# Embedding gather, three pairwise-interaction layers over 39 fields, and a top MLP

A Trainium2 kernel in raw Bass, and a series of changes to it. Each change is traced through the code, then its result is given.

The kernel processes 1024 samples as 32 chunks of 32, four chunks to a group, and pipelines three interaction layers so that one step works on layer 0 of chunk s+2, layer 1 of chunk s+1 and layer 2 of chunk s. GpSimd gathers embeddings, the tensor engine transposes them, and the scalar engine stores them to DRAM, from which the sync engine reloads `lx`, `ly`, `xa` and the hidden maps `hb`. The vector engine forms elementwise products: plain ones go into the four-slot ring `zp`, and split ones into two-slot rings that the scalar and vector engines divide into a high and a low part. The tensor engine multiplies the products by weights into four PSUM accumulators, which the scalar engine evacuates, and a three-layer MLP runs once per group. Counting semaphores order the engines; `plain_no`, `split_no` and `acc_no` give each product or accumulator its running number, and unrolled edge steps surround one hardware loop over the groups.

## The inputs

The reference program's inputs, by name, type and shape:

~~~text
dense_ctx: float32 [1024, 16]
ids: int32 [1024, 39]
tbl_0: float32 [1000, 16]
tbl_1: float32 [1000, 16]
tbl_2: float32 [1250, 16]
tbl_3: float32 [125000, 16]
tbl_4: float32 [1000, 16]
tbl_5: float32 [125000, 16]
tbl_6: float32 [12500, 16]
tbl_7: float32 [1250, 16]
tbl_8: float32 [125000, 16]
tbl_9: float32 [1000, 16]
tbl_10: float32 [1250, 16]
tbl_11: float32 [12500, 16]
tbl_12: float32 [12500, 16]
tbl_13: float32 [125000, 16]
tbl_14: float32 [12500, 16]
tbl_15: float32 [12500, 16]
tbl_16: float32 [1250, 16]
tbl_17: float32 [1250, 16]
tbl_18: float32 [1000, 16]
tbl_19: float32 [1250, 16]
tbl_20: float32 [12500, 16]
tbl_21: float32 [12500, 16]
tbl_22: float32 [1250, 16]
tbl_23: float32 [12500, 16]
tbl_24: float32 [1250, 16]
tbl_25: float32 [1000, 16]
tbl_26: float32 [1000, 16]
tbl_27: float32 [125000, 16]
tbl_28: float32 [125000, 16]
tbl_29: float32 [125000, 16]
tbl_30: float32 [1000, 16]
tbl_31: float32 [12500, 16]
tbl_32: float32 [125000, 16]
tbl_33: float32 [12500, 16]
tbl_34: float32 [1250, 16]
tbl_35: float32 [125000, 16]
tbl_36: float32 [12500, 16]
tbl_37: float32 [125000, 16]
tbl_38: float32 [1250, 16]
W_top1: float32 [272, 512]
b_top1: float32 [512]
W_top2: float32 [512, 256]
b_top2: float32 [256]
W_top3: float32 [256, 1]
L0_rec_W0: float32 [1521, 128]
L0_rec_W1: float32 [2496, 128]
L0_rec_W2: float32 [2496, 128]
L0_rec_b0: float32 [128]
L0_rec_b1: float32 [128]
L0_rec_b2: float32 [128]
~~~

## The kernel

This version passes the check below.

~~~python
from contextlib import ExitStack
import numpy as np
import concourse.bass as bass
from concourse import mybir
F32 = mybir.dt.float32
F32R = mybir.dt.float32r
I32 = mybir.dt.int32
U32 = mybir.dt.uint32
ALU = mybir.AluOpType
ACT = mybir.ActivationFunctionType
AX = mybir.AxisListType
P = 128
FIELDS = 39
FP = 40
D = 16
BATCH = 1024
GROUPS = BATCH // P
K = 4
CHUNKS = GROUPS * K
B = P // K
N = D * B
E = P // B
GATHERS = FP // E
HALF = GATHERS // 2 * D
S = 128
H = 64
QI, QN = 5, 8
RJ, RN = 4, 16
PAIR_TILES = QI * RJ
ROT, ROWS0 = 3, 3 * FP
FAR = 23
TILES0 = (4, 3)
AGAIN = 25
M1, M2 = 512, 256
T1, T2 = M1 // P, M2 // P
DENSE = 16
SPLIT_OPS = ((0,), (0, 1), (0, 1))
PLAIN_OPS = ((1,), (2, 3, 4), (2, 3, 4))
ORDER = ((1, 0), (2, 0, 3, 1, 4), (2, 0, 3, 1, 4))
PLAIN_RING, SPLIT_RING, ACC_RING = 4, 2, 4
SPLIT_TILE = (0, 4, 12)
SPLIT_TILES = 20
class Chunk:
    def __init__(self, g, k, first=None):
        self.g, self.k = g, k
        self.c = K * g + k
        self.edge = self.c if isinstance(self.c, int) else None
        self.like = Chunk(first, k) if first is not None else self
def count_before(sizes, layer, chunk):
    a, b, c = sizes
    step = chunk.c + layer - 2
    if chunk.edge is None or 0 <= chunk.edge + layer - 2 <= CHUNKS - 3:
        return 2 * a + b + (a + b + c) * step + (0, a, a + b)[layer]
    if step < 0:
        return (step + 2) * a + (0, a, 0)[layer]
    full = 2 * a + b + (a + b + c) * (CHUNKS - 2)
    return full + (step - (CHUNKS - 2)) * (b + c) + (0, 0, b if step == CHUNKS - 2 else 0)[layer]
def plain_no(layer, chunk, op):
    return count_before([len(x) for x in PLAIN_OPS], layer, chunk) + PLAIN_OPS[layer].index(op)
def split_no(layer, chunk, op):
    return count_before([len(x) for x in SPLIT_OPS], layer, chunk) + SPLIT_OPS[layer].index(op)
def acc_no(layer, chunk):
    return count_before([1, 1, 1], layer, chunk)
def build(nc, io):
    ctx = ExitStack()
    with ctx:
        def sb(name, shape, dt=F32):
            return ctx.enter_context(nc.sbuf_tensor(name, shape, dt))
        def ps(name, shape):
            return ctx.enter_context(nc.psum_tensor(name, shape, F32))
        def sem(name):
            return ctx.enter_context(nc.semaphore(name))
        x_rows = nc.dram_tensor("x_rows", (GROUPS, K, FP + AGAIN, N), F32).ap()
        h_rows = [nc.dram_tensor(f"h{n}_rows", (GROUPS, K, H, N), F32).ap() for n in (1, 2)]
        wp0 = sb("wp0", [ROWS0, TILES0[1], S])
        wp12 = [sb(f"wp{n}", [P, RJ * len(PLAIN_OPS[n]), S]) for n in (1, 2)]
        ws = sb("ws", [P, 2, SPLIT_TILES, S], F32R)
        wt1 = sb("wt1", [P, 2, M1])
        wt1d = sb("wt1d", [DENSE, M1])
        wt2 = sb("wt2", [P, T1, M2])
        wt3 = sb("wt3", [P, T2])
        bias = sb("bias", [P, 3])
        bt1 = sb("bt1", [P, T1])
        bt2 = sb("bt2", [P, T2])
        dense_y = sb("dense_y", [33, BATCH])
        dense = dense_y[0:DENSE, :]
        y = dense_y[32:33, :]
        ident = sb("ident", [P, P])
        ids = sb("ids", [P, K, GATHERS], I32)
        table_start = sb("table_start", [P, GATHERS], I32)
        index = sb("index", [P, K, GATHERS], I32)
        xg = sb("xg", [P, K, GATHERS, D])
        xt = sb("xt", [HALF, 2, 2, E, B])
        lx = sb("lx", [ROWS0, 2, N])
        ly = sb("ly", [ROWS0, 4, N])
        xa = sb("xa", [P, 2, QI, N])
        hb = [sb(f"hb{n}", [P, RJ, N]) for n in (1, 2)]
        zp = sb("zp", [P, PLAIN_RING, 4, N])
        zs = sb("zs", [P, SPLIT_RING, 4, N])
        zh = sb("zh", [P, SPLIT_RING, 4, N], F32R)
        zl = sb("zl", [P, SPLIT_RING, 4, N], F32R)
        hst = sb("hst", [P, N])
        r01 = sb("r01", [P, K, N])
        r2 = sb("r2", [P, K, N])
        sum01 = sb("sum01", [P, K, B])
        sum2 = sb("sum2", [P, K, B])
        h1 = sb("h1", [P, T1, P])
        h2 = sb("h2", [P, T2, P])
        acc = [ps(f"acc{k}", [P, N]) for k in range(ACC_RING)]
        xt_ps = [ps(f"xt_ps{i}", [P, 2, P]) for i in range(2)]
        h1_ps = ps("h1_ps", [P, T1, P])
        h2_ps = ps("h2_ps", [P, 4, P])
        w_loaded = sem("w_loaded")
        wp_loaded = sem("wp_loaded")
        small_loaded = sem("small_loaded")
        w0_folded = sem("w0_folded")
        w_high = sem("w_high")
        w_low = sem("w_low")
        ident_zeroed = sem("ident_zeroed")
        ident_made = sem("ident_made")
        ids_loaded = sem("ids_loaded")
        starts_loaded = sem("starts_loaded")
        index_ready = sem("index_ready")
        gathered = [sem(f"gathered{k}") for k in range(K)]
        x_transposed = sem("x_transposed")
        xt_copied = sem("xt_copied")
        x_stored = [sem(f"x_stored{i}") for i in range(2)]
        l0_loaded = [sem(f"l0_loaded{i}") for i in range(2)]
        xa_loaded = [sem(f"xa_loaded{i}") for i in range(2)]
        hb_loaded = [sem(f"hb{n}_loaded") for n in (1, 2)]
        plain_ready = sem("plain_ready")
        plain_used = sem("plain_used")
        split_product = sem("split_product")
        high_ready = sem("high_ready")
        split_ready = sem("split_ready")
        split_used = sem("split_used")
        acc_copied = sem("acc_copied")
        h_copied = sem("h_copied")
        h_stored = [sem(f"h{n}_stored") for n in (1, 2)]
        r01_summed = sem("r01_summed")
        r2_summed = sem("r2_summed")
        mlp1_done = sem("mlp1_done")
        h1_ready = sem("h1_ready")
        mlp2_done = sem("mlp2_done")
        h2_ready = sem("h2_ready")
        mlp3_done = sem("mlp3_done")
        y_ready = sem("y_ready")
        y_stored = sem("y_stored")
        block = ctx.enter_context(nc.Block())
        def loop_chunk(g, j):
            return Chunk(g + j // K, j % K, j // K)
        def loop_step(g, j):
            return [loop_chunk(g, j + ahead) for ahead in (2, 1, 0)]
        def edge_chunk(c):
            return Chunk(c // K, c % K) if 0 <= c < CHUNKS else None
        def edge_step(c):
            return [edge_chunk(x) for x in (c + 2, c + 1, c)]
        AFTER_LOOP = range(K * (GROUPS - 1) + 1, CHUNKS)
        def window(view, steps):
            return bass.AP(view.tensor, view.offset, steps)
        SMALL = [(wt1, "wt1"), (wt1d, "wt1d"), (wt2, "wt2"), (wt3, "wt3"), (bias, "bias"), (bt1, "bt1"),
                 (bt2, "bt2"), (dense, "dense")]
        def flat(ap):
            return ap.rearrange("p a s -> p (a s)")
        STORES = 4
        def l0_operands(x):
            return (r2[0:ROWS0, 0:2, :], hb[1][0:ROWS0]) if x.edge == 1 else (lx[:], ly[:])
        def hb_of(layer, x):
            return hb[0] if x.edge == CHUNKS - 1 else hb[layer - 1]
        raw = [zp[0:ROWS0, 2, 0, 0:4 * S], flat(zp[:, 0])[:, 0:8 * S], flat(zp[:, 1])[:, 0:8 * S]]
        w0b = flat(zp[0:ROWS0, 3])[:, 0:7 * S]
        @block.sync
        def _(sp):
            sp.dma_start(raw[0], flat(io["w0a"][:, 0:4])).then_inc(w_loaded, 16)
            sp.dma_start(flat(wp0[:]), flat(io["w0a"][:, 4:7])).then_inc(w_loaded, 16)
            sp.dma_start(w0b, flat(io["w0b"])).then_inc(w_loaded, 16)
            for n in (1, 2):
                sp.dma_start(raw[n], flat(io[f"w{n}"][:, 0:8])).then_inc(w_loaded, 16)
                sp.dma_start(wp12[n - 1][:], io[f"w{n}"][:, 8:]).then_inc(wp_loaded, 16)
            for dst, name in SMALL:
                sp.dma_start(dst[:] if dst is not dense else dst, io[name]).then_inc(small_loaded, 16)
            def load_l0(x):
                sp.wait_ge(x_stored[x.k % 2], STORES * 16 * (2 * x.g + x.k // 2 + 1))
                lx, ly = l0_operands(x)
                for c in range(ROT):
                    sp.dma_start(lx[FP * c:FP * (c + 1)],
                                 window(x_rows[x.g, x.k], [[N, FP], [FAR * N, 2], [1, N]])).then_inc(l0_loaded[x.k % 2], 16)
                    sp.dma_start(ly[FP * c:FP * (c + 1)],
                                 window(x_rows[x.g, x.k, c:c + 1], [[N, FP], [ROT * N, 4], [1, N]])
                                 ).then_inc(l0_loaded[x.k % 2], 16)
            def load_xa(x, i):
                sp.dma_start(xa[:, x.k % 2, i], window(x_rows[x.g, x.k, i:i + 1], [[0, RN], [QI * N, QN], [1, N]])
                             ).then_inc(xa_loaded[x.k % 2], 16)
            def load_hb(layer, x):
                sp.wait_ge(h_stored[layer - 1], 16 * (x.c + 1))
                sp.dma_start(hb_of(layer, x)[:], window(h_rows[layer - 1][x.g, x.k],
                                                      [[RJ * N, RN], [0, QN], [1, RJ * N]])
                             ).then_inc(hb_loaded[layer - 1], 16)
            def used(layer, x, op):
                sp.wait_ge(plain_ready, plain_no(layer, x, op) + 1)
            def step(now, after):
                x0, x1, x2 = now
                n0, n1, n2 = after
                if n0:
                    used(0, x0, 1)
                    load_l0(n0)
                if n1:
                    used(1, x1, QI - 1)
                    load_hb(1, n1)
                    for op, free in ((2, (0, 2)), (3, (1, 3)), (4, (4,))):
                        if x2:
                            used(2, x2, op)
                        for i in free:
                            load_xa(n1, i)
                if n2:
                    if x2 and n2.edge != CHUNKS - 1:
                        used(2, x2, QI - 1)
                    elif n2.edge == CHUNKS - 1:
                        used(1, x1, QI - 1)
                    load_hb(2, n2)
            c0, c1 = Chunk(0, 0), Chunk(0, 1)
            load_l0(c0)
            for i in range(QI):
                load_xa(c0, i)
            load_l0(c1)
            load_hb(1, c0)
            step(edge_step(-1), edge_step(0))
            step(edge_step(0), edge_step(1))
            with sp.Fori(0, GROUPS - 1) as g:
                for j in range(1, K + 1):
                    step(loop_step(g, j), loop_step(g, j + 1))
            for c in AFTER_LOOP:
                step(edge_step(c), edge_step(c + 1))
        @block.gpsimd
        def _(pool):
            def load_ids(g):
                pool.dma_start(ids[:], io["ids"][g]).then_inc(ids_loaded, 16)
            def make_index():
                nc.gpsimd.tensor_tensor(index[:], ids[:], table_start[:].unsqueeze(1).to_broadcast([P, K, GATHERS]),
                                        ALU.add).then_inc(index_ready, 1)
            def gather():
                for k in range(K):
                    for m in range(GATHERS):
                        nc.gpsimd.indirect_dma_start(
                            xg[:, k, m, :], None, io["table"],
                            bass.IndirectOffsetOnAxis(index[:, k, m:m + 1].bitcast(U32), 0)
                        ).then_inc(gathered[k], 16)
            load_ids(0)
            pool.dma_start(table_start[:], io["table_start"]).then_inc(starts_loaded, 16)
            nc.gpsimd.memset(ident[:], 0.0).then_inc(ident_zeroed, 1)
            pool.wait_ge(ident_zeroed, 1)
            nc.gpsimd.affine_select(out=ident[:], in_=ident[:], compare_op=ALU.not_equal, fill=1.0, base=0,
                                    pattern=[[-1, P]], channel_multiplier=1).then_inc(ident_made, 1)
            pool.wait_ge(starts_loaded, 16)
            pool.wait_ge(ids_loaded, 16)
            make_index()
            pool.wait_ge(index_ready, 1)
            with pool.Fori(0, GROUPS - 1) as g:
                gather()
                load_ids(g + 1)
                for k in range(K):
                    pool.wait_ge(gathered[k], 16 * GATHERS * (g + 1))
                pool.wait_ge(ids_loaded, 16 * (g + 2))
                make_index()
                pool.wait_ge(index_ready, g + 2)
                pool.wait_ge(x_transposed, K * (g + 1))
            gather()
        @block.vector
        def _(dve):
            dve.wait_ge(w_loaded, 16 * 5)
            nc.vector.tensor_tensor(raw[0], raw[0], w0b[:, 0:4 * S], ALU.add).then_inc(w0_folded, 1)
            nc.vector.tensor_tensor(flat(wp0[:]), flat(wp0[:]), w0b[:, 4 * S:], ALU.add).then_inc(w0_folded, 1)
            for layer in range(3):
                rows = ROWS0 if layer == 0 else P
                tiles = slice(SPLIT_TILE[layer], SPLIT_TILE[layer] + (4 if layer == 0 else 8))
                dve.wait_ge(w_high, layer + 1)
                nc.vector.tensor_tensor(flat(ws[0:rows, 1, tiles]), raw[layer],
                                        flat(ws[0:rows, 0, tiles]).bitcast(F32), ALU.subtract).then_inc(w_low, 1)
            dve.wait_ge(w_low, 3)
            def operands(layer, x, op):
                if layer == 0:
                    tiles = TILES0[op]
                    lx, ly = l0_operands(x)
                    return (lx[:, op:op + 1, :].to_broadcast([ROWS0, tiles, N]), ly[:, 4 - tiles:4, :])
                return xa[:, x.k % 2, op:op + 1, :].to_broadcast([P, RJ, N]), hb_of(layer, x)[:]
            def z_slot(ring, n, layer, tiles=4):
                return ring[0:ROWS0 if layer == 0 else P, n, 0:tiles, :]
            def plain(layer, x, op):
                n = plain_no(layer, x, op)
                if x.edge is None or n >= PLAIN_RING:
                    dve.wait_ge(plain_used, n - PLAIN_RING + 1)
                a, b = operands(layer, x, op)
                out = z_slot(zp, plain_no(layer, x.like, op) % PLAIN_RING, layer, TILES0[1] if layer == 0 else 4)
                nc.vector.tensor_tensor(out, a, b, ALU.mult).then_inc(plain_ready, 1)
            def split(layer, x, op):
                n = split_no(layer, x, op)
                if x.edge is None or n >= SPLIT_RING:
                    dve.wait_ge(split_ready, n - SPLIT_RING + 1)
                a, b = operands(layer, x, op)
                out = z_slot(zs, split_no(layer, x.like, op) % SPLIT_RING, layer)
                nc.vector.tensor_tensor(out, a, b, ALU.mult).then_inc(split_product, 1)
            def low(layer, x, op):
                n = split_no(layer, x.like, op) % SPLIT_RING
                dve.wait_ge(high_ready, split_no(layer, x, op) + 1)
                nc.vector.tensor_tensor(z_slot(zl, n, layer), z_slot(zs, n, layer),
                                        z_slot(zh, n, layer).bitcast(F32), ALU.subtract).then_inc(split_ready, 1)
            def sum_positions(out, r, x, count, done):
                chunks = slice(x.k + 1 - count, x.k + 1)
                nc.vector.tensor_reduce(out[:, chunks], r[:, chunks].rearrange("p k (d b) -> p k b d", b=B), AX.X,
                                        ALU.add).then_inc(done, 1)
            def pair01(x):
                dve.wait_ge(acc_copied, acc_no(1, x) + 1)
                sum_positions(sum01, r01, x, 2, r01_summed)
            def sum_last2(x, count=2):
                dve.wait_ge(acc_copied, acc_no(2, x) + 1)
                sum_positions(sum2, r2, x, count, r2_summed)
            def step(now, odd=False, before2=None):
                x0, x1, x2 = now
                if x0:
                    dve.wait_ge(l0_loaded[x0.k % 2], 16 * 2 * ROT * (2 * x0.g + x0.k // 2 + 1))
                    split(0, x0, 0)
                    plain(0, x0, 1)
                if x1:
                    dve.wait_ge(xa_loaded[x1.k % 2], 16 * QI * (2 * x1.g + x1.k // 2 + 1))
                    dve.wait_ge(hb_loaded[0], 16 * (x1.c + 1))
                    split(1, x1, 0)
                if x0:
                    low(0, x0, 0)
                if odd:
                    pair01(x2)
                if x1:
                    plain(1, x1, 2)
                    split(1, x1, 1)
                    low(1, x1, 0)
                    plain(1, x1, 3)
                    low(1, x1, 1)
                    if before2 and not odd:
                        sum_last2(before2)
                    plain(1, x1, 4)
                if x2:
                    dve.wait_ge(hb_loaded[1], 16 * (x2.c + 1))
                    split(2, x2, 0)
                    plain(2, x2, 2)
                    split(2, x2, 1)
                    low(2, x2, 0)
                    plain(2, x2, 3)
                    low(2, x2, 1)
                    plain(2, x2, 4)
            for c in (-2, -1, 0):
                step(edge_step(c))
            with dve.Fori(0, GROUPS - 1) as g:
                for j in range(1, K + 1):
                    step(loop_step(g, j), odd=j % 2 == 1, before2=loop_chunk(g, j - 1))
            for c in AFTER_LOOP:
                step(edge_step(c), odd=c % 2 == 1, before2=edge_chunk(c - 1))
            for c in (CHUNKS - 2, CHUNKS - 1):
                sum_last2(edge_chunk(c), 1)
        @block.tensor
        def _(pe):
            def transpose(x):
                pe.wait_ge(gathered[x.k], 16 * GATHERS * (x.g + 1))
                if x.edge is None or x.edge >= 2:
                    pe.wait_ge(xt_copied, x.c - 1)
                columns = xg[:, x.k].rearrange("p m d -> p (m d)")
                for half in range(2):
                    last = nc.tensor.transpose(xt_ps[x.k % 2][0:HALF, half, :],
                                               columns[:, half * HALF:(half + 1) * HALF], ident[:])
                last.then_inc(x_transposed, 1)
            def layer_ops(layer, x, ops):
                rows = ROWS0 if layer == 0 else P
                a = acc_no(layer, x)
                out = acc[acc_no(layer, x.like) % ACC_RING][:]
                for op in ops:
                    first, final = op == ORDER[layer][0], op == ORDER[layer][-1]
                    if first and (x.edge is None or a >= ACC_RING):
                        pe.wait_ge(acc_copied, a - ACC_RING + 1)
                    tiles = TILES0[op] if layer == 0 else RJ
                    if op in PLAIN_OPS[layer]:
                        pe.wait_ge(plain_ready, plain_no(layer, x, op) + 1)
                        slot = plain_no(layer, x.like, op) % PLAIN_RING
                        w = wp0 if layer == 0 else wp12[layer - 1]
                        t0 = 0 if layer == 0 else RJ * (op - 2)
                        passes = [(w[:, t0 + j, :], zp[0:rows, slot, j, :]) for j in range(tiles)]
                        used = plain_used
                    else:
                        pe.wait_ge(split_ready, split_no(layer, x, op) + 1)
                        slot = split_no(layer, x.like, op) % SPLIT_RING
                        t0 = SPLIT_TILE[layer] + RJ * op
                        passes = []
                        for j in range(tiles):
                            high, low = ws[0:rows, 0, t0 + j, :], ws[0:rows, 1, t0 + j, :]
                            zhj, zlj = zh[0:rows, slot, j, :], zl[0:rows, slot, j, :]
                            passes += [(low, zhj), (high, zlj), (high, zhj)]
                        used = split_used
                    for n, (w, z) in enumerate(passes):
                        last = nc.tensor.matmul(out, w, z, start=(first and n == 0),
                                                stop=(final and n == len(passes) - 1))
                    last.then_inc(used, 1)
            def mlp1(g):
                pe.wait_ge(r01_summed, 2 * (g + 1))
                pe.wait_ge(r2_summed, 2 * (g + 1) + (1 if isinstance(g, int) else 0))
                for t in range(T1):
                    m = slice(t * P, (t + 1) * P)
                    nc.tensor.matmul(h1_ps[:, t, :], wt1[:, 0, m], flat(sum01[:]), start=True, stop=False)
                    nc.tensor.matmul(h1_ps[:, t, :], wt1[:, 1, m], flat(sum2[:]), start=False, stop=False)
                    last = nc.tensor.matmul(h1_ps[:, t, :], wt1d[:, m], dense[:, bass.ds(g * P, P)],
                                            start=False, stop=True)
                last.then_inc(mlp1_done, 1)
            def mlp2(g):
                pe.wait_ge(h1_ready, g + 1)
                for t in range(T2):
                    for s in range(T1):
                        last = nc.tensor.matmul(h2_ps[:, t, :], wt2[:, s, t * P:(t + 1) * P], h1[:, s, :],
                                                start=(s == 0), stop=(s == T1 - 1))
                last.then_inc(mlp2_done, 1)
            def mlp3(g):
                pe.wait_ge(h2_ready, g + 1)
                for s in range(T2):
                    last = nc.tensor.matmul(h2_ps[0:1, 2, :], wt3[:, s:s + 1], h2[:, s, :],
                                            start=(s == 0), stop=(s == T2 - 1))
                last.then_inc(mlp3_done, 1)
            def step(now, ahead, group_done=None):
                x0, x1, x2 = now
                if x0:
                    layer_ops(0, x0, ORDER[0])
                if ahead:
                    transpose(ahead)
                if x1:
                    layer_ops(1, x1, ORDER[1])
                if group_done is not None:
                    mlp1(group_done)
                if x2:
                    layer_ops(2, x2, ORDER[2][:2])
                    if group_done is not None:
                        mlp2(group_done)
                    layer_ops(2, x2, ORDER[2][2:3])
                    if group_done is not None:
                        mlp3(group_done)
                    layer_ops(2, x2, ORDER[2][3:])
            pe.wait_ge(ident_made, 1)
            transpose(edge_chunk(0))
            transpose(edge_chunk(1))
            pe.wait_ge(w0_folded, 2)
            pe.wait_ge(w_low, 3)
            pe.wait_ge(wp_loaded, 32)
            pe.wait_ge(small_loaded, 16 * len(SMALL))
            for c in (-2, -1, 0):
                step(edge_step(c), edge_chunk(c + 3) if c > -2 else None)
            with pe.Fori(0, GROUPS - 1) as g:
                for j in range(1, K + 1):
                    step(loop_step(g, j), loop_chunk(g, j + 3), group_done=g if j == K else None)
            for c in AFTER_LOOP:
                step(edge_step(c), edge_chunk(c + 3))
            mlp1(GROUPS - 1)
            mlp2(GROUPS - 1)
            mlp3(GROUPS - 1)
        @block.scalar
        def _(act):
            def high(layer, x, op):
                n = split_no(layer, x, op)
                slot = split_no(layer, x.like, op) % SPLIT_RING
                rows = ROWS0 if layer == 0 else P
                if x.edge is None or n >= SPLIT_RING:
                    act.wait_ge(split_used, n - SPLIT_RING + 1)
                act.wait_ge(split_product, n + 1)
                nc.scalar.copy(zh[0:rows, slot], zs[0:rows, slot]).then_inc(high_ready, 1)
            def copy_xt(x):
                if x.edge is None or x.edge >= 2:
                    act.wait_ge(x_stored[x.k % 2], STORES * 16 * (2 * x.g + x.k // 2))
                act.wait_ge(x_transposed, x.c + 1)
                nc.scalar.copy(xt[:, x.k % 2], xt_ps[x.k % 2][0:HALF]).then_inc(xt_copied, 1)
                act.wait_ge(xt_copied, x.c + 1)
                for start, half, es in ((0, 0, E), (0, 1, E), (FP, 0, 3), (FP, 1, 2)):
                    row = start + half * GATHERS // 2
                    act.dma_start(window(x_rows[x.g, x.k, row:row + 1], [[B, HALF], [GATHERS * N, es], [1, B]]),
                                  xt[:, x.k % 2, half, 0:es]).then_inc(x_stored[x.k % 2], 16)
            def relu(out, in_, col):
                rows = slice(out.start_partition(), out.start_partition() + out.shape[0])
                return nc.scalar.activation(out, in_, ACT.Relu, bias=bias[rows, col:col + 1])
            def hidden(layer, x, src, rows):
                n = count_before([1, 1, 0], layer, x)
                relu(hst[rows, :], src[rows, :], layer).then_inc(h_copied, 1)
                act.wait_ge(h_copied, n + 1)
                act.dma_start(h_rows[layer][x.g, x.k], hst[rows, :]).then_inc(h_stored[layer], 16)
            low_rows, high_rows = slice(0, H), slice(H, S)
            def out0(x):
                act.wait_ge(split_used, split_no(0, x, 0) + 1)
                src = acc[acc_no(0, x.like) % ACC_RING]
                if x.edge == 1:
                    act.wait_ge(h_stored[0], 16)
                hidden(0, x, src, low_rows)
                if x.k % 2 == 0 and (x.edge is None or x.edge >= K):
                    act.wait_ge(r01_summed, 2 * x.g + x.k // 2 - 1)
                relu(r01[high_rows, x.k, :], src[high_rows, :], 0).then_inc(acc_copied, 1)
            def out1(x):
                act.wait_ge(plain_used, plain_no(1, x, QI - 1) + 1)
                src = acc[acc_no(1, x.like) % ACC_RING]
                hidden(1, x, src, high_rows)
                relu(r01[low_rows, x.k, :], src[low_rows, :], 1).then_inc(acc_copied, 1)
            def out2(x):
                act.wait_ge(plain_used, plain_no(2, x, QI - 1) + 1)
                relu(r2[:, x.k, :], acc[acc_no(2, x.like) % ACC_RING][:], 2).then_inc(acc_copied, 1)
            def mlp1(g):
                act.wait_ge(mlp1_done, g + 1)
                for t in range(T1):
                    last = nc.scalar.activation(h1[:, t, :], h1_ps[:, t, :], ACT.Relu, bias=bt1[:, t:t + 1])
                last.then_inc(h1_ready, 1)
            def mlp2(g):
                act.wait_ge(mlp2_done, g + 1)
                for t in range(T2):
                    last = nc.scalar.activation(h2[:, t, :], h2_ps[:, t, :], ACT.Relu, bias=bt2[:, t:t + 1])
                last.then_inc(h2_ready, 1)
            def mlp3(g):
                act.wait_ge(mlp3_done, g + 1)
                nc.scalar.copy(y[:, bass.ds(g * P, P)], h2_ps[0:1, 2, :]).then_inc(y_ready, 1)
            def step(now, ahead, before2=None, group_done=None):
                x0, x1, x2 = now
                if x0:
                    high(0, x0, 0)
                if x1:
                    high(1, x1, 0)
                if before2:
                    out2(before2)
                if x1:
                    high(1, x1, 1)
                if x0:
                    out0(x0)
                if ahead:
                    copy_xt(ahead)
                if x2:
                    high(2, x2, 0)
                    high(2, x2, 1)
                if x1:
                    out1(x1)
                if group_done is not None:
                    mlp1(group_done)
                    mlp2(group_done)
                    mlp3(group_done)
            act.wait_ge(w_loaded, 16 * 5)
            act.wait_ge(w0_folded, 1)
            for layer in range(3):
                rows = ROWS0 if layer == 0 else P
                tiles = slice(SPLIT_TILE[layer], SPLIT_TILE[layer] + (4 if layer == 0 else 8))
                nc.scalar.copy(flat(ws[0:rows, 0, tiles]), raw[layer]).then_inc(w_high, 1)
            act.wait_ge(small_loaded, 16 * len(SMALL))
            copy_xt(edge_chunk(0))
            copy_xt(edge_chunk(1))
            for c in (-2, -1, 0):
                step(edge_step(c), edge_chunk(c + 3) if c > -2 else None)
            with act.Fori(0, GROUPS - 1) as g:
                for j in range(1, K + 1):
                    step(loop_step(g, j), loop_chunk(g, j + 3), loop_chunk(g, j - 1),
                         group_done=g if j == K else None)
            for c in AFTER_LOOP:
                step(edge_step(c), edge_chunk(c + 3), edge_chunk(c - 1))
            out2(edge_chunk(CHUNKS - 1))
            mlp1(GROUPS - 1)
            mlp2(GROUPS - 1)
            mlp3(GROUPS - 1)
            act.wait_ge(y_ready, GROUPS)
            act.dma_start(io["out"], y).then_inc(y_stored, 16)
            act.wait_ge(y_stored, 16)
def tile_rows0(W):
    Wp = np.zeros((FP, FP, S), W.dtype)
    Wp[:FIELDS, :FIELDS] = W.reshape(FIELDS, FIELDS, S)
    ab, ba = np.zeros((2, ROWS0, sum(TILES0), S), W.dtype)
    t = 0
    for u, tiles in enumerate(TILES0):
        for v in range(4 - tiles, 4):
            for c in range(ROT):
                for f in range(FP):
                    a, b = (f + FAR * u) % FP, (f + ROT * v + c) % FP
                    ab[FP * c + f, t] = Wp[a, b]
                    if (a - b) % FP not in (0, FP // 2):
                        ba[FP * c + f, t] = Wp[b, a]
            t += 1
    return ab, ba
def tile_rows12(W, maps):
    Wp = np.zeros((QN * QI, H, S), W.dtype)
    Wp[:FIELDS] = W.reshape(FIELDS, H, S)[:, :, maps]
    return Wp.reshape(QN, QI, RN, RJ, S).transpose(2, 0, 1, 3, 4).reshape(P, PAIR_TILES, S)
def kernel(**inputs):
    import concourse.bacc as bacc
    from concourse.bass_utils import run_bass_kernel_spmd
    a = {name: np.asarray(v) for name, v in inputs.items()}
    direct_first = np.r_[H:S, 0:H]
    w0a, w0b = tile_rows0(a["L0_rec_W0"])
    top1 = a["W_top1"]
    tables = [a[f"tbl_{f}"] for f in range(FIELDS)]
    starts = np.cumsum([0, *(len(t) for t in tables)]).astype(np.int32)
    arrays = {
        "ids": np.pad(a["ids"], ((0, 0), (0, FP - FIELDS))).reshape(GROUPS, K, B, E, GATHERS)
                 .transpose(0, 3, 2, 1, 4).reshape(GROUPS, P, K, GATHERS),
        "table_start": np.repeat(starts.reshape(E, GATHERS), B, axis=0),
        "table": np.concatenate([*tables, np.zeros((1, D), tables[0].dtype)]),
        "w0a": w0a, "w0b": w0b,
        "w1": tile_rows12(a["L0_rec_W1"], direct_first),
        "w2": tile_rows12(a["L0_rec_W2"], np.arange(S)),
        "wt1": np.stack([np.concatenate([top1[H:S], top1[0:H]]), top1[S:2 * S]], axis=1),
        "wt1d": top1[2 * S:],
        "wt2": a["W_top2"].reshape(T1, P, M2).transpose(1, 0, 2),
        "wt3": a["W_top3"].reshape(T2, P).T,
        "bias": np.stack([a["L0_rec_b0"], a["L0_rec_b1"][direct_first], a["L0_rec_b2"]], axis=1),
        "bt1": a["b_top1"].reshape(T1, P).T,
        "bt2": a["b_top2"].reshape(T2, P).T,
        "dense": a["dense_ctx"].T,
    }
    arrays = {name: np.ascontiguousarray(v) for name, v in arrays.items()}
    nc = bacc.Bacc("TRN2", target_bir_lowering=False, num_devices=1)
    io = {name: nc.dram_tensor("in_" + name, v.shape, mybir.dt.from_np(v.dtype), kind="ExternalInput").ap()
          for name, v in arrays.items()}
    io["out"] = nc.dram_tensor("out_y", (1, BATCH), F32, kind="ExternalOutput").ap()
    build(nc, io)
    r = run_bass_kernel_spmd(nc, [{"in_" + name: v for name, v in arrays.items()}], core_ids=[0])
    return r.results[0]["out_y"].reshape(BATCH, 1)
~~~

## The check

Each version is built for the chip and then run in the instruction-level simulator with its race detector on. The run must end, and the outputs must be finite and agree with the reference within bounds. A version can fail by a data race (a PSUM bank conflict among them), a semaphore race, a deadlock, NaN or inf, wrong values, a read of memory that it has not written, or a refusal by the build. The simulator fills memory that was never written with NaN and refuses most reads of bytes that still belong to an earlier tile.

## Change 1, to the kernel above

This one passes the check and is taken as given; some later changes start from it.

~~~diff
--- before.py
+++ after.py
@@ -59,6 +59,8 @@
     return count_before([len(x) for x in PLAIN_OPS], layer, chunk) + PLAIN_OPS[layer].index(op)
 def split_no(layer, chunk, op):
     return count_before([len(x) for x in SPLIT_OPS], layer, chunk) + SPLIT_OPS[layer].index(op)
+def pair_first(layer, chunk):
+    return plain_no(layer, chunk.like, 3) % PLAIN_RING == PLAIN_RING - 1
 def acc_no(layer, chunk):
     return count_before([1, 1, 1], layer, chunk)
 def build(nc, io):
@@ -207,7 +209,11 @@
                 if n1:
                     used(1, x1, QI - 1)
                     load_hb(1, n1)
-                    for op, free in ((2, (0, 2)), (3, (1, 3)), (4, (4,))):
+                    if x2 and pair_first(2, x2):
+                        steps = ((2, (0, 2)), (4, (1, 3, 4)))
+                    else:
+                        steps = ((2, (0, 2)), (3, (1, 3)), (4, (4,)))
+                    for op, free in steps:
                         if x2:
                             used(2, x2, op)
                         for i in free:
@@ -292,6 +298,14 @@
                 a, b = operands(layer, x, op)
                 out = z_slot(zp, plain_no(layer, x.like, op) % PLAIN_RING, layer, TILES0[1] if layer == 0 else 4)
                 nc.vector.tensor_tensor(out, a, b, ALU.mult).then_inc(plain_ready, 1)
+            def plain_pair(layer, x, op):
+                n = plain_no(layer, x, op + 1)
+                if x.edge is None or n >= PLAIN_RING:
+                    dve.wait_ge(plain_used, n - PLAIN_RING + 1)
+                slot = plain_no(layer, x.like, op) % PLAIN_RING
+                a = xa[:, x.k % 2, op:op + 2, :].unsqueeze(2).to_broadcast([P, 2, RJ, N])
+                b = hb_of(layer, x)[:].unsqueeze(1).to_broadcast([P, 2, RJ, N])
+                nc.vector.tensor_tensor(zp[:, slot:slot + 2], a, b, ALU.mult).then_inc(plain_ready, 2)
             def split(layer, x, op):
                 n = split_no(layer, x, op)
                 if x.edge is None or n >= SPLIT_RING:
@@ -329,23 +343,33 @@
                 if odd:
                     pair01(x2)
                 if x1:
-                    plain(1, x1, 2)
+                    if pair_first(1, x1):
+                        plain_pair(1, x1, 2)
+                    else:
+                        plain(1, x1, 2)
                     split(1, x1, 1)
                     low(1, x1, 0)
-                    plain(1, x1, 3)
+                    if pair_first(1, x1):
+                        plain(1, x1, 4)
+                    else:
+                        plain_pair(1, x1, 3)
                     low(1, x1, 1)
                     if before2 and not odd:
                         sum_last2(before2)
-                    plain(1, x1, 4)
                 if x2:
                     dve.wait_ge(hb_loaded[1], 16 * (x2.c + 1))
                     split(2, x2, 0)
-                    plain(2, x2, 2)
+                    if pair_first(2, x2):
+                        plain_pair(2, x2, 2)
+                    else:
+                        plain(2, x2, 2)
                     split(2, x2, 1)
                     low(2, x2, 0)
-                    plain(2, x2, 3)
+                    if pair_first(2, x2):
+                        plain(2, x2, 4)
+                    else:
+                        plain_pair(2, x2, 3)
                     low(2, x2, 1)
-                    plain(2, x2, 4)
             for c in (-2, -1, 0):
                 step(edge_step(c))
             with dve.Fori(0, GROUPS - 1) as g:
~~~

## Change 2, on top of change 1

~~~diff
--- before.py
+++ after.py
@@ -343,16 +343,10 @@
                 if odd:
                     pair01(x2)
                 if x1:
-                    if pair_first(1, x1):
-                        plain_pair(1, x1, 2)
-                    else:
-                        plain(1, x1, 2)
+                    plain(1, x1, 2)
                     split(1, x1, 1)
                     low(1, x1, 0)
-                    if pair_first(1, x1):
-                        plain(1, x1, 4)
-                    else:
-                        plain_pair(1, x1, 3)
+                    plain(1, x1, 3)
                     low(1, x1, 1)
                     if before2 and not odd:
                         sum_last2(before2)
~~~

The change replaces layer 1's `pair_first` branches in the vector engine's `step` with single `plain` calls and leaves layer 2's pairing as it is. Two things are to be checked: whether every op in `PLAIN_OPS[1]` is written to `zp` and counted in `plain_ready` once per chunk, and whether the `plain_no` values that the tensor and sync engines wait for match the order of the products.

`PLAIN_OPS[1]` is (2, 3, 4), but the new layer 1 lines call `plain` for ops 2 and 3 only. In the version it starts from, op 4 came from the removed `plain(1, x1, 4)` or from `plain_pair(1, x1, 3)`. For chunk 0, products 2 and 3 fill slots 2 and 3, while product 4, due in slot 0, is neither written nor counted, and `plain_ready` stands at 4.

For op 4 of chunk 0 the tensor engine waits for `plain_no(1, x, op) + 1`, which is 5. The vector engine goes on to `plain(0, x0, 1)` of chunk 2: product 5, in slot 1, which needs only `plain_used` at 2. Its increment is the fifth, so the wait passes on the wrong product.

The matmuls then read `zp[0:rows, slot, j, :]` with 128 rows, slot 0 and j from 0 to 3. Slot 0 holds the staged `raw[1]`, 1024 columns or tiles 0 and 1, overlaid by chunk 0's layer 0 product on 120 rows and tiles 0 to 2. At j = 2, rows 120 to 127 of `zp` were never written, so the matmul reads unwritten memory.

Verdict: it reads memory that it has not written, or goes out of bounds.

Result: the version read memory that it had not written, or went out of bounds.

~~~text
RuntimeError: Attempt to read data for sbuf tensor zp (id: 29) accessed memory that's partially uninitialized
~~~

## Change 3, to the kernel above

~~~diff
--- before.py
+++ after.py
@@ -125,7 +125,7 @@
         x_transposed = sem("x_transposed")
         xt_copied = sem("xt_copied")
         x_stored = [sem(f"x_stored{i}") for i in range(2)]
-        l0_loaded = [sem(f"l0_loaded{i}") for i in range(2)]
+        l0_loaded = sem("l0_loaded")
         xa_loaded = [sem(f"xa_loaded{i}") for i in range(2)]
         hb_loaded = [sem(f"hb{n}_loaded") for n in (1, 2)]
         plain_ready = sem("plain_ready")
@@ -184,10 +184,10 @@
                 lx, ly = l0_operands(x)
                 for c in range(ROT):
                     sp.dma_start(lx[FP * c:FP * (c + 1)],
-                                 window(x_rows[x.g, x.k], [[N, FP], [FAR * N, 2], [1, N]])).then_inc(l0_loaded[x.k % 2], 16)
+                                 window(x_rows[x.g, x.k], [[N, FP], [FAR * N, 2], [1, N]])).then_inc(l0_loaded, 16)
                     sp.dma_start(ly[FP * c:FP * (c + 1)],
                                  window(x_rows[x.g, x.k, c:c + 1], [[N, FP], [ROT * N, 4], [1, N]])
-                                 ).then_inc(l0_loaded[x.k % 2], 16)
+                                 ).then_inc(l0_loaded, 16)
             def load_xa(x, i):
                 sp.dma_start(xa[:, x.k % 2, i], window(x_rows[x.g, x.k, i:i + 1], [[0, RN], [QI * N, QN], [1, N]])
                              ).then_inc(xa_loaded[x.k % 2], 16)
@@ -317,7 +317,7 @@
             def step(now, odd=False, before2=None):
                 x0, x1, x2 = now
                 if x0:
-                    dve.wait_ge(l0_loaded[x0.k % 2], 16 * 2 * ROT * (2 * x0.g + x0.k // 2 + 1))
+                    dve.wait_ge(l0_loaded, 16 * 2 * ROT * (x0.c + 1))
                     split(0, x0, 0)
                     plain(0, x0, 1)
                 if x1:
~~~

The change replaces the two `l0_loaded` semaphores, chosen by chunk parity, with a single one whose threshold counts all chunks. Two things are to be checked: whether `l0_loaded` reaching `16 * 2 * ROT * (x0.c + 1)` implies that all six transfers of `x0` have landed, from `load_l0(c0)` and `load_l0(c1)` onward, and whether that threshold equals the increments issued through `x0` in both edge and loop steps.

The sync engine issues `load_l0(c0)`, five `load_xa` transfers and then `load_l0(c1)`. Each `load_l0` issues 2 x `ROT` = 6 transfers of 16, so chunk 0 contributes 96 to `l0_loaded` and chunk 1 another 96. The only wait inside `load_l0(c1)` is on `x_stored[1]`, which the scalar engine's stores raise; the vector engine's use of chunk 0 does not hold it back. Chunk 1's increments can therefore arrive while a transfer of chunk 0 is still moving. The Trainium skill's page on DMA bandwidth and descriptors says that a transfer's 16 arrives in parts from independent engines and that a later transfer can fill an earlier one's count. The vector engine's first wait, for 96, can thus be met with part of `lx` or `ly` missing when `split(0, x0, 0)` reads them.

The threshold itself, `16 * 2 * ROT * (x0.c + 1)`, equals the increments issued through `x0`, since `c` is `K * g + k` in edge and loop steps alike. From chunk 2 on, `used(0, x0, 1)` holds each load until the previous chunk's product is done. The unordered pair is chunks 0 and 1, where an equal total does not show whose transfers landed.

Verdict: it fails with a semaphore race.

Result: the version failed with a semaphore race.

~~~text
SemaphoreRace: SP (I-80) increments semaphore 119:l0_loaded from 96 to 112 and is not ordered after DVE (I-748)'s wait for it >= 96, which can be met by SP (I-68) (incremented it to 16), SP (I-69) (incremented it to 32), SP (I-70) (incremented it to 48), SP (I-71) (incremented it to 64), SP (I-72) (incremented it to 80), SP (I-73) (incremented it to 96) and also by SP (I-69) (incremented it to 32), SP (I-70) (incremented it to 48), SP (I-71) (incremented it to 64), SP (I-72) (incremented it to 80), SP (I-73) (incremented it to 96) and this update: on hardware the wait may pass after either.
~~~

## Change 4, on top of change 1

~~~diff
--- before.py
+++ after.py
@@ -359,17 +359,12 @@
                 if x2:
                     dve.wait_ge(hb_loaded[1], 16 * (x2.c + 1))
                     split(2, x2, 0)
-                    if pair_first(2, x2):
-                        plain_pair(2, x2, 2)
-                    else:
-                        plain(2, x2, 2)
+                    plain(2, x2, 2)
                     split(2, x2, 1)
                     low(2, x2, 0)
-                    if pair_first(2, x2):
-                        plain(2, x2, 4)
-                    else:
-                        plain_pair(2, x2, 3)
+                    plain(2, x2, 3)
                     low(2, x2, 1)
+                    plain(2, x2, 4)
             for c in (-2, -1, 0):
                 step(edge_step(c))
             with dve.Fori(0, GROUPS - 1) as g:
~~~

The change replaces layer 2's paired products in the vector engine's `step` with three single `plain` calls, leaving layer 1's pairing and the sync engine's `pair_first` branch in place. Two things are to be checked: whether the sync engine's waits on `plain_ready` still place each `load_xa` after the last read of its slice, and whether ops 2, 3 and 4 each fill their `zp` slot in `plain_no` order.

The vector engine's layer 2 order is now split 0, `plain` 2, split 1, low 0, `plain` 3, low 1, `plain` 4, and op i reads slice i of `xa`. The sync engine reloads those slices for `n1`, which shares parity with `x2`. Where `pair_first(2, x2)` holds, it waits for op 2 and frees 0 and 2, then waits for op 4 and frees 1, 3 and 4; split 1 and `plain` 3 both stand before `plain` 4 in the vector queue, which the Trainium skill's PSUM page calls strict FIFO. Elsewhere op 3's count frees 1 and 3 after split 1, and op 4's count frees 4. Both branches issue five loads, and the vector engine first needs them in the next step, so each load is ordered and none is awaited too early.

In step s, for s from 0 to 29, the three layer 2 products are numbers 9+7s to 11+7s. In step 3, where `pair_first` is true, they are 30, 31 and 32, in slots 2, 3 and 0. Each `plain` waits for `plain_used` at `n - PLAIN_RING + 1`, so product n-4 has left the slot, and adds 1 to `plain_ready`. The three increments follow `plain_no` order and match the tensor engine's waits.

Verdict: it passes the check.

Result: the version passed the check.
